# A change to a kernel

A Trainium2 kernel in raw Bass. Each change is traced through the code before it is run; then its result is given, and at the end why.

## The inputs

From the reference program:

~~~python
kernel_name = 'mk_decoder_postln_d2_seqx_r8_702ef8'
~~~

The reference program's inputs, by name, type and shape:

~~~text
x: float32 [16, 100, 128]
ctx_1024: float32 [16, 1444, 128]
_lenS2: int32 [16]
L0_attn_decay: float32 [128]
L0_attn_Wr: float32 [128, 128]
L0_attn_br: float32 [128]
L0_attn_Wg: float32 [128, 128]
L0_attn_bg: float32 [128]
L0_attn_Wo: float32 [128, 128]
L0_attn_bo: float32 [128]
L0_attn_ln_w: float32 [128]
L0_attn_ln_b: float32 [128]
L0_xattn_Wq: float32 [128, 1024]
L0_xattn_Wk: float32 [128, 1024]
L0_xattn_Wv: float32 [128, 1024]
L0_xattn_Wo: float32 [1024, 128]
L0_xattn_q_norm_w: float32 [64]
L0_xattn_k_norm_w: float32 [64]
L0_ffn_router_weight: float32 [8, 128]
L0_ffn_router_bias: float32 [8]
L0_ffn_gate_up_proj: float32 [8, 128, 512]
L0_ffn_gate_up_bias: float32 [8, 512]
L0_ffn_down_proj: float32 [8, 256, 128]
L0_ffn_down_bias: float32 [8, 128]
L1_attn_Wq: float32 [128, 128]
L1_attn_bq: float32 [128]
L1_attn_Wk: float32 [128, 128]
L1_attn_bk: float32 [128]
L1_attn_Wv: float32 [128, 128]
L1_attn_bv: float32 [128]
L1_attn_Wo: float32 [128, 128]
L1_attn_bo: float32 [128]
L1_xattn_Wq: float32 [16, 128, 8]
L1_xattn_bq: float32 [16, 8]
L1_xattn_Wk: float32 [16, 128, 8]
L1_xattn_bk: float32 [16, 8]
L1_xattn_Wv: float32 [16, 128, 8]
L1_xattn_bv: float32 [16, 8]
L1_xattn_Wo: float32 [128, 128]
L1_xattn_bo: float32 [128]
L1_ffn_gate_w: float32 [128, 8]
L1_ffn_gate_b: float32 [8]
L1_ffn_W1: float32 [8, 128, 512]
L1_ffn_b1: float32 [8, 512]
L1_ffn_W2: float32 [8, 512, 128]
L1_ffn_b2: float32 [8, 128]
~~~

## The kernel

This version passes the check below. Parts that the changes do not touch are left out, as marked.

~~~python
from contextlib import ExitStack
import concourse.bass as bass
from concourse import mybir
ALU = mybir.AluOpType
ACT = mybir.ActivationFunctionType
F32 = mybir.dt.float32
BF16 = mybir.dt.bfloat16
F32R = mybir.dt.float32r
I32 = mybir.dt.int32
AX_X = mybir.AxisListType.X
B, L, D = 16, 100, 128
T = B * L
S = 1444
CH = 12
# ... lines 15 to 22 left out
STACK = 3 * 4 * HD1
# ... lines 24 to 28 left out
def off(c):
    return SP_FULL * c + min(c, S % CH)
# ... lines 31 to 320 left out
def cross_attention_0(nc, k, ctxT_d, ctxN_d, x, xT, wq, wkq, wvo, ctx_in, ctx_high, ctx_low, wk_high, wk_low, ahead):
    NS = 2 * CH
    with Net(nc) as n:
# ... lines 324 to 346 left out
        ring = n.ps("ring", 4)
# ... lines 348 to 373 left out
        s_exp = n.sem("s_exp")
# ... lines 375 to 379 left out
        ITEMS = NS + 2
        TAIL_STEP, DEN_STEP = 3, 15
        TAIL_ITEM, DEN_ITEM = TAIL_STEP, DEN_STEP + 1
        item_of = [s + (s >= TAIL_STEP) + (s >= DEN_STEP) for s in range(NS)]
# ... lines 384 to 387 left out
        norms_at = [[] for s in range(NS)]
        for i in range(NS):
            norms_at[FIRST_NORM + i * 3 // 4].append(i)
        def unit(b, i):
            if isinstance(b, int) and b >= B - 1 and i > 0 or isinstance(b, int) and b >= B:
                return UNITS * B + (1 if b == B - 1 else 2)  - 1
            return UNITS * (b + 1) + i - 1
        def twice(b, i):
            return 3 if isinstance(b, int) and b == -1 and i == 8 else 1
        before = [("q", 1), ("q", 2)] + [("k", s) for s in range(8)] + [("t", 3), ("t", 4)]
        for s in range(8, NS):
# ... lines 399 to 401 left out
        def norm_bank(j, s):
            return pvb if isinstance(j, int) and j == 0 and s % 2 else knb
        block = n.ctx.enter_context(nc.Block())
        @block.sync
        def _(sp):
# ... lines 407 to 420 left out
            with sp.Fori(0, (B - 2) // 2) as i:
                for u in range(2):
                    sp.wait_ge(s_ctx_low, 2 * i + u + 1)
                    load_turned(2 * i + u + 2)
                    sp.wait_ge(s_pv, NS * (2 * i + u + 1))
# ... lines 426 to 434 left out
        def _(pe):
            def key_norm_unit(j, u, s):
                c = s // 2
                if not (isinstance(j, int) and j == 0):
                    pe.wait_ge(s_sq, NS * j + s)
                elif s >= 2:
                    pe.wait_ge(s_sq, s - 1)
                at, heads = slice(off(c), off(c) + rows(c)), slice(512 * (s % 2), 512 * (s % 2) + 512)
# ... lines 443 to 446 left out
            def qbank(b, i):
                if not (isinstance(b, int) and b == -1 and i == 1):
# ... lines 449 to 476 left out
            def slot(b, i):
                if not (isinstance(b, int) and b == 0 and i < 2):
                    pe.wait_ge(s_free, ITEMS * b + i - 1)
                return 2 * (i % 2)
            def den_item(b, i, half, done):
                r = slot(b, i)
                pe.wait_ge(s_acc, done)
                for a in range(2):
                    t = pe.matmul(ring[:, r + a, 0:4 * L], k["ones"][0:SP_MAX, :],
                                  acc[half][:, a * 4 * L:(a + 1) * 4 * L], start=True, stop=True)
                t.then_inc(s_item, 1)
            def score(b, u, s):
# ... lines 489 to 492 left out
                for a in range(2):
                    at = slice(off(c), off(c) + rows(c))
                    heads = slice(half * HALF + a * 4 * L, half * HALF + (a + 1) * 4 * L)
                    dst = ring[0:rows(c), r + a, 0:4 * L]
# ... lines 497 to 499 left out
                t.then_inc(s_item, 2 if isinstance(b, int) and b == 0 and s == TAIL_STEP - 1 else 1)
            def weigh(b, u, s):
                c = s % CH
                if c == 0 and not (isinstance(b, int) and b == 0 and s == 0):
                    pe.wait_ge(s_oraw, 2 * b + s // CH)
                pe.wait_ge(s_exp, NS * b + s + 1)
# ... lines 506 to 510 left out
            def batch(b, u, nth, prep=True, tail=True):
                for s in range(NS):
                    if s == TAIL_STEP and tail:
                        den_item(b, TAIL_ITEM, 1, NS * b)
                    if s == DEN_STEP:
                        den_item(b, DEN_ITEM, 0, NS * b + CH)
# ... lines 517 to 524 left out
                    elif tail:
                        weigh(b - 1, 1 - u, NS - LAG + s)
# ... lines 527 to 545 left out
            for s in range(NS - LAG, NS):
                weigh(B - 1, 1, s)
            den_item(B, 0, 1, NS * B)
            out_unit(B, 0, 1, 2 * B)
        @block.scalar
        def _(act):
            def keep_high(j, u):
                act.wait_ge(s_ctx_in, 16 * j)
                if not (isinstance(j, int) and j < 2):
# ... lines 555 to 560 left out
            def square(j, s):
                r = rows(s // 2)
                act.wait_ge(s_kn, NS * j + s + 1)
                if not (isinstance(j, int) and j == 0 and s < 2):
                    act.wait_ge(s_ss, NS * j + s - 1)
# ... lines 566 to 570 left out
            def key_root(j):
                act.wait_ge(s_ss, NS * (j + 1))
                act.activation(ksd[:, :, :].rearrange("p c h -> p (c h)"), kss[:, :, :].rearrange("p c h -> p (c h)"),
                               ACT.Sqrt, bias=k["eps"][0:SP_MAX, 0:1], scale=1.0 / HD0).then_inc(s_ksd, 1)
            def batch(b, u, nth, prep=True, tail=True):
                for s in range(NS):
# ... lines 577 to 583 left out
                    act.activation(p[s % 4][0:r, :], p[s % 4][0:r, :], ACT.Exp,
                                   bias=bias[u][0:r, c:c + 1]).then_inc(s_exp, 1)
# ... lines 586 to 605 left out
        def _(pool):
# ... lines 607 to 610 left out
            def take_tokens(j):
                if not (isinstance(j, int) and j == 0):
# ... lines 613 to 617 left out
            def batch(b, u, nth, prep=True, tail=True):
                for s in range(NS):
# ... lines 620 to 629 left out
                    if c == 1:
                        if not (isinstance(b, int) and b == 0):
                            pool.wait_ge(s_item, ITEMS * b + TAIL_ITEM + 1 if half else ITEMS * (b - 1) + DEN_ITEM + 1)
                        pool.wait_ge(s_exp, NS * b + s + 1)
                        pool.tensor_tensor(acc[half][0:r, :], p[(s - 1) % 4][0:r, :], p[s % 4][0:r, :],
                                           ALU.add).then_inc(s_acc, 2)
                    else:
                        pool.wait_ge(s_exp, NS * b + s + 1)
                        pool.wait_ge(s_acc, NS * b + s)
# ... lines 639 to 644 left out
        def _(dve):
            def sum_squares(j, s):
                r = rows(s // 2)
                dve.wait_ge(s_sq, NS * j + s + 1)
# ... lines 649 to 682 left out
            def scale_scores(b, u, s):
# ... lines 684 to 688 left out
                if not (isinstance(b, int) and b == 0 and s < 4):
                    dve.wait_ge(s_pv, NS * b + s - 3)
                    dve.wait_ge(s_acc, NS * b + s - 3)
                scale = krs[u][0:r, c, 8 * half:8 * half + 8].rearrange("p (a h) -> p a h", a=2)
                dve.tensor_tensor(p[s % 4][0:r, :].rearrange("p (a h l) -> p a h l", a=2, h=4),
                                  ring[0:r, 2 * (i % 2):2 * (i % 2) + 2, 0:4 * L].rearrange("p a (h l) -> p a h l", h=4),
                                  scale.unsqueeze(3).to_broadcast([r, 2, 4, L]), ALU.mult)\
                   .then_inc(s_free, 2 if isinstance(b, int) and b == 0 and s == TAIL_STEP - 1 else 1)
            def take_bias(j, u):
                if not (isinstance(j, int) and j < 2):
                    dve.wait_ge(s_exp, NS * (j - 1))
                dve.tensor_scalar(bias[u][:, :], k["mask_bias"][:, bass.ds(j, 1), :].rearrange("p b c -> p (b c)"),
                                  0.0, None, ALU.add).then_inc(s_bias, 1)
            def take_sums(b, half):
                dve.wait_ge(s_pv, NS * b + CH * (half + 1))
                dve.tensor_copy(oraw[:, :].rearrange("p (a n) -> p a n", a=2), pvb[:, :, 0:4 * L]).then_inc(s_oraw, 1)
            def take_softmax_sums(b, i):
                dve.wait_ge(s_item, ITEMS * b + i + 1)
                r = 2 * (i % 2)
                dve.tensor_copy(rden[:, :].rearrange("p (a n) -> p a n", a=2), ring[:, r:r + 2, 0:4 * L])\
# ... lines 709 to 717 left out
            def batch(b, u, nth, prep=True, tail=True):
                for s in range(NS):
# ... lines 720 to 879 left out
def experts(nc, tag, k, x, x_high, x_low, w_high, w_low, b_up, w_down, b_downT, shareT, pick, gated):
# ... lines 881 to 883 left out
    with Net(nc) as n:
# ... lines 885 to 904 left out
        SLOTS = 4 // products
# ... lines 906 to 912 left out
        def first(g, e=0, m=1):
            return isinstance(g, int) and g == 0 and e < m
        @block.tensor
        def _(pe):
# ... lines 917 to 921 left out
            def ups(g, e):
                for j in range(chunks):
                    u = chunks * e + j
                    if not first(g, u, SLOTS):
                        if gated:
                            pe.wait_ge(s_gate, U * g + u + 1 - SLOTS)
                            pe.wait_ge(s_up, U * g + u + 1 - SLOTS)
                        else:
                            pe.wait_ge(s_hid, U * g + u + 1 - SLOTS)
                    for v in range(products):
                        dst = banks[:, products * (u % SLOTS) + v, 0:N]
# ... lines 933 to 1204 left out
def cross_attention_1(nc, k, ctxT_d, x, xT, ahead):
    NS = 2 * CH
    SLOTS = 3
    LAG = 2
    TILES = -(-HEADS * L // D)
    THIRDS = [(off(0), off(4)), (off(4), off(8)), (off(8), S)]
    with Net(nc) as n:
# ... lines 1212 to 1214 left out
        kstack = [n.sb(f"c1_kstack{u}", [D, 4, S], F32R) for u in range(2)]
# ... lines 1216 to 1218 left out
        qbias = n.sb("c1_qbias", [STACK, 4])
        qall = n.sb("c1_qall", [STACK, 4, L])
        qparts = n.sb("c1_qparts", [STACK, 4, L], F32R)
        qstack = [n.sb(f"c1_qstack{u}", [STACK + 1, TILES * D], F32R) for u in range(2)]
# ... lines 1223 to 1231 left out
        ring = n.ps("c1_ring", SLOTS)
        pvb = n.ps("c1_pvb", 1)
        denb = n.ps("c1_denb", 1)
        aux = n.ps("c1_aux", SLOTS)
# ... lines 1236 to 1248 left out
        s_score = n.sem("c1_s_score")
        s_exp = n.sem("c1_s_exp")
# ... lines 1251 to 1257 left out
        def unit(b, i):
            if isinstance(b, int) and b >= B - 1:
                return UNITS * B + b - (B - 1)
            return UNITS * (b + 1) + i
        def twice(b, i):
            return 2 if isinstance(b, int) and b <= 0 and i == TAIL - 1 else 1
# ... lines 1264 to 1274 left out
            batch(B - 1, 1, 0, prep=False)
        def planned(s, prep, tail):
            for i in plan.get(s, []):
                if tail if i == TAIL else prep:
                    yield i
        @block.sync
        def _(sp):
            def load(b, u):
                sp.dma_start(ctxT[u][:, :], ctxT_d[bass.ds(b, 1), :, :].rearrange("b d s -> (b d) s"))\
                  .then_inc(s_ctx[u], 16)
            def stack_keys(b, u):
                sp.wait_ge(s_ufree, unit(b - 1, 3))
                for g in range(4):
                    for part, src in enumerate((khigh, khigh, klow)):
                        sp.dma_start(kstack[u][32 * part:32 * part + 32, g, :].bitcast(F32),
                                     src[32 * g:32 * g + 32, :].bitcast(F32)).then_inc(s_stack, 16)
            def send_row(b, u):
                sp.wait_ge(s_ufree, unit(b - 1, TURN) + 1)
                sp.dma_start(qstack[u][STACK:STACK + 1, :].bitcast(F32).rearrange("a (t p) -> a t p", t=TILES),
                             neg[:, :].bitcast(F32)).then_inc(s_row, 16)
            load(0, 0)
            load(1, 1)
            stack_keys(0, 0)
            for dst, src in ahead:
                sp.dma_start(dst, src).then_inc(s_ahead, 16)
            send_row(0, 0)
            with sp.Fori(0, (B - 2) // 2) as i:
                for u in range(2):
                    b = 2 * i + u
                    sp.wait_ge(s_unit, unit(b - 1, TAIL))
                    load(b + 2, u)
                    stack_keys(b + 1, 1 - u)
                    send_row(b + 1, 1 - u)
            stack_keys(B - 1, 1)
            send_row(B - 1, 1)
            sp.wait_ge(s_ahead, 16 * len(ahead))
        @block.tensor
        def _(pe):
            def do(b, u, i):
                before = unit(b, i)
                last = isinstance(b, int) and b >= B - 1
                if last:
                    pe.wait_ge(s_ufree, before)
                elif not (isinstance(b, int) and b == -1 and i < SLOTS):
                    pe.wait_ge(s_ufree, before + 1 - SLOTS)
                bank = i % SLOTS
                if i < 3:
                    lo, hi = THIRDS[i]
                    t = pe.matmul(aux[:, bank, 0:hi - lo], k["wk2"][:, :], ctxT[u][:, lo:hi], start=True, stop=True)
                elif i == 3:
                    tokens = xT[:, bass.ds((b + 1) * L, L)]
                    for g in range(4):
                        pe.matmul(aux[0:STACK, bank, g * L:(g + 1) * L], k["wq2_thrice"][:, g, :], tokens,
                                  start=True, stop=True)
                    t = pe.matmul(aux[:, bank, 4 * L:5 * L], k["wq2"][:, :], tokens, start=True, stop=True)
                elif i < TAIL:
                    for a in range(4):
                        c = 4 * (i - 4) + a
                        t = pe.matmul(aux[0:rows(c), bank, a * D:(a + 1) * D], ctxT[u][:, off(c):off(c) + rows(c)],
                                      k["wv2"][:, :], start=True, stop=True)
                elif i == TAIL:
                    pe.wait_ge(s_cat, b)
                    t = pe.matmul(aux[0:L, bank, 0:D], cat[:, :], k["wo2T"][:, :], start=True, stop=True)
                elif i < TURN:
                    t_, part = (i - MAXIMA) // 3, (i - MAXIMA) % 3
                    lo, hi = THIRDS[part]
                    if i == MAXIMA:
                        pe.wait_ge(s_k16, b + 2)
                        pe.wait_ge(s_q16, b + 2)
                    m = min(D, HEADS * L - t_ * D)
                    t = pe.matmul(aux[0:m, bank, 0:hi - lo], q16[:, t_ * D:t_ * D + m], k16[:, lo:hi],
                                  start=True, stop=True)
                else:
                    pe.wait_ge(s_neg, b + 2)
                    t = pe.transpose(aux[0:TILES, bank, 0:D], negmx[:, :], k["ident"][:, :])
                t.then_inc(s_unit, twice(b, i))
            def score(b, u, s):
                half, c = s // CH, s % CH
                r = rows(c)
                if s == 0:
# ... lines 1355 to 1366 stand in the diff
                if c == 0 and not (isinstance(b, int) and b == 0):
                    pe.wait_ge(s_take, 2 * b + half - 1)
                pe.wait_ge(s_exp, 2 * (NS * b + s + 1))
                st, sp_ = c == 0, c == CH - 1
                for a in range(2):
                    g = 2 * half + a
                    pe.matmul(pvb[32 * g:32 * g + 32, 0, 0:4 * L], v[u][0:r, c, 32 * g:32 * g + 32],
                              p[s % 4][0:r, a * 4 * L:(a + 1) * 4 * L], start=st, stop=sp_)
                for a in range(2):
                    q = (2 * half + a + 2) % 4
                    t = pe.matmul(denb[32 * q:32 * q + 32, 0, 0:4 * L], k["ones"][0:r, 0:32],
                                  p[s % 4][0:r, a * 4 * L:(a + 1) * 4 * L], start=st, stop=sp_)
                t.then_inc(s_pv, 1)
            def batch(b, u, nth, prep=True, tail=True):
                if prep:
                    pe.wait_ge(s_ctx[1 - u], 16 * nth)
                for s in range(NS):
                    units = list(planned(s, prep, tail))
                    first = max(0, len(units) - 2)
                    for i in units[:first]:
                        do(b, 1 - u, i)
                    score(b, u, s)
                    for i in units[first:first + 1]:
                        do(b, 1 - u, i)
                    if s >= LAG:
                        weigh(b, u, s - LAG)
                    elif tail:
                        weigh(b - 1, 1 - u, NS - LAG + s)
                    for i in units[first + 1:]:
                        do(b, 1 - u, i)
            pe.wait_ge(s_ctx[0], 16)
            for i in first_plan:
                do(-1, 0, i)
            pe.wait_ge(s_ones, 2)
            batches(pe, batch)
            for s in range(NS - LAG, NS):
                weigh(B - 1, 1, s)
            do(B, 0, TAIL)
        @block.scalar
        def _(act):
            def keep_high(b, i):
                if i == 0 and not (isinstance(b, int) and b == -1):
                    act.wait_ge(s_stack, 12 * 16 * (b + 1))
                    act.wait_ge(s_k16, b + 1)
                lo, hi = THIRDS[i]
                act.wait_ge(s_unit, unit(b, i) + 1)
                act.activation(khigh[:, lo:hi], aux[:, i % SLOTS, 0:hi - lo], ACT.Identity,
                               bias=k["bk2"][:, 0:1]).then_inc(s_high, 1)
            def keep_high_queries(b):
                act.wait_ge(s_ufree, unit(b, 3) + 1)
                if not (isinstance(b, int) and b == -1):
                    act.wait_ge(s_qstack, b + 1)
                act.activation(qparts[:, :, :], qall[:, :, :], ACT.Copy).then_inc(s_qhigh, 1)
            def narrow(b):
                act.wait_ge(s_ufree, unit(b, 3))
                act.wait_ge(s_high, 3 * (b + 2))
                act.activation(k16[:, :], khigh[:, :].bitcast(F32), ACT.Copy).then_inc(s_k16, 1)
            def batch(b, u, nth, prep=True, tail=True):
                for s in range(NS):
# ... lines 1426 to 1433 stand in the diff
                        keep_high(b, s)
                    if prep and s == 2:
                        keep_high_queries(b)
                        narrow(b)
            for i in range(3):
                keep_high(-1, i)
            keep_high_queries(-1)
            narrow(-1)
            batches(act, batch)
        @block.gpsimd
        def _(pool):
            def stack_queries(b, u):
                pool.wait_ge(s_ufree, unit(b, 3) + 1)
                if not (isinstance(b, int) and b == -1):
                    pool.wait_ge(s_neg, b + 1)
                pool.tensor_tensor(q16[:, :].rearrange("p (h l) -> p h l", h=HEADS), over_heads(k["head_of"][:, :], L),
                                   qT[:, :].unsqueeze(1).to_broadcast([D, HEADS, L]), ALU.mult).then_inc(s_q16, 1)
                pool.wait_ge(s_qhigh, b + 2)
                pool.wait_ge(s_q16, b + 2)
                low = slice(32, 64)
                pool.tensor_tensor(qparts[low, :, :], qall[low, :, :], qparts[low, :, :].bitcast(F32),
                                   ALU.subtract).then_inc(s_qlow, 1)
                pool.wait_ge(s_qlow, b + 2)
                for g in range(4):
                    t = pool.tensor_tensor(
                        qstack[u][0:STACK, 4 * g * L:4 * (g + 1) * L].rearrange("p (h l) -> p h l", h=4),
                        over_heads(k["head_in_four"][0:STACK, :], L),
                        qparts[:, g, :].bitcast(F32).unsqueeze(1).to_broadcast([STACK, 4, L]), ALU.mult)
                t.then_inc(s_qstack, 1)
            def batch(b, u, nth, prep=True, tail=True):
                if prep:
                    stack_queries(b, 1 - u)
            def set_ones(u):
                pool.memset(kstack[u][STACK:STACK + 1, :, :].bitcast(F32), 1.0).then_inc(s_ones, 1)
            set_ones(0)
            pool.wait_ge(s_ones, 1)
            stack_queries(-1, 0)
            pool.wait_ge(s_qstack, 1)
            set_ones(1)
            batches(pool, batch)
        @block.vector
        def _(dve):
            def take(b, u, i):
                dve.wait_ge(s_unit, unit(b, i) + 1)
                bank = aux[:, i % SLOTS, :]
                j = b + 1
                if i < 3:
                    lo, hi = THIRDS[i]
                    dve.wait_ge(s_high, 3 * j + i + 1)
                    dve.scalar_tensor_tensor(out=klow[:, lo:hi], in0=bank[:, 0:hi - lo], scalar=k["bk2"][:, 0:1],
                                             in1=khigh[:, lo:hi].bitcast(F32), op0=ALU.add,
                                             op1=ALU.subtract).then_inc(s_ufree, 1)
                elif i == 3:
                    if not (isinstance(b, int) and b == -1):
                        dve.wait_ge(s_q16, j)
                        dve.wait_ge(s_qlow, j)
                    dve.tensor_scalar(qT[:, :], bank[:, 4 * L:5 * L], k["bq2"][:, 0:1], HD1 ** -0.5, ALU.add, ALU.mult)
                    dve.scalar_tensor_tensor(out=qall[:, :, :], in0=bank[0:STACK, 0:4 * L].rearrange("p (g l) -> p g l", g=4),
                                             scalar=HD1 ** -0.5, in1=over_heads(qbias[:, :], L), op0=ALU.mult,
                                             op1=ALU.add).then_inc(s_ufree, 1)
                elif i < TAIL:
                    c = 4 * (i - 4)
                    r = rows(c)
                    dve.tensor_copy(v[u][0:r, c:c + 4, :].rearrange("p c d -> p (c d)"), bank[0:r, :])\
                       .then_inc(s_ufree, twice(b, i))
                elif i == TAIL:
                    xb = x[:, bass.ds(b - 1, 1), :].rearrange("l b d -> l (b d)")
                    dve.tensor_tensor(xb, xb, bank[0:L, 0:D], ALU.add).then_inc(s_ufree, 1)
                elif i < TURN:
                    t_, part = (i - MAXIMA) // 3, (i - MAXIMA) % 3
                    lo, hi = THIRDS[part]
                    m = min(D, HEADS * L - t_ * D)
                    dve.tensor_reduce(mx[0:m, t_, part:part + 1], bank[0:m, 0:hi - lo], AX_X,
                                      ALU.max).then_inc(s_ufree, 1)
                    if i == TURN - 1:
                        dve.wait_ge(s_ufree, unit(b, i) + 1)
                        dve.tensor_reduce(negmx[:, :], mx[:, :, :], AX_X, ALU.max, negate=True).then_inc(s_neg, 1)
                else:
                    if not (isinstance(b, int) and b == -1):
                        dve.wait_ge(s_row, 16 * j)
                    dve.tensor_copy(neg[:, :], bank[0:TILES, 0:D]).then_inc(s_ufree, 1)
            def take_half(b, half):
                lo = 64 * half
                for dst, src, at in ((own, pvb, lo), (own_den, denb, 64 - lo)):
                    dve.wait_ge(s_pv, NS * b + CH * (half + 1))
# ... lines 1519 to 1533 left out
            def batch(b, u, nth, prep=True, tail=True):
                for s in range(NS):
# ... lines 1536 to 1557 left out
def decoder(nc, a, out):
    with Net(nc) as n:
# ... lines 1560 to 1592 left out
        k["wq2_thrice"] = load("wq2_thrice", [D, 4, STACK])
        k["bq2_thrice"] = load("bq2_thrice", [STACK, 4])
# ... lines 1595 to 1746 left out
~~~

## The check

Each version is built for the chip and then run in the instruction-level simulator with its race detector on. The run must end, and the outputs must be finite and agree with the reference within bounds. A version can fail by a data race, a semaphore race, a deadlock, NaN or inf, wrong values, a read of memory that it has not written, or a refusal by the build. The simulator fills memory that was never written with NaN and refuses most reads of bytes that still belong to an earlier tile.

## Change 1, to the kernel above

~~~diff
--- before.py
+++ after.py
@@ -1355,12 +1355,13 @@
                     pe.wait_ge(s_row, 16 * (b + 1))
                     pe.wait_ge(s_stack, 12 * 16 * (b + 1))
                     pe.wait_ge(s_qstack, b + 1)
+                if not (isinstance(b, int) and b == 0 and s == 0):
+                    pe.wait_ge(s_exp, 2 * (NS * b + s) - 1)
                 for a in range(2):
                     g, i = 2 * half + a, 2 * s + a
-                    if not (isinstance(b, int) and b == 0 and i < SLOTS):
-                        pe.wait_ge(s_exp, 2 * NS * b + i + 1 - SLOTS)
-                    pe.matmul(ring[0:r, i % SLOTS, 0:4 * L], kstack[u][0:STACK + 1, g, off(c):off(c) + r],
-                                  qstack[u][:, 4 * g * L:4 * (g + 1) * L], start=True, stop=True).then_inc(s_score, 1)
+                    t = pe.matmul(ring[0:r, i % SLOTS, 0:4 * L], kstack[u][0:STACK + 1, g, off(c):off(c) + r],
+                                  qstack[u][:, 4 * g * L:4 * (g + 1) * L], start=True, stop=True)
+                t.then_inc(s_score, 1)
             def weigh(b, u, s):
                 half, c = s // CH, s % CH
                 r = rows(c)
@@ -1426,8 +1427,8 @@
                     r = rows(s % CH)
                     if not (isinstance(b, int) and b == 0 and s < 4):
                         act.wait_ge(s_pv, NS * b + s - 3)
+                    act.wait_ge(s_score, NS * b + s + 1)
                     for a in range(2):
-                        act.wait_ge(s_score, 2 * (NS * b + s) + a + 1)
                         act.activation(p[s % 4][0:r, a * 4 * L:(a + 1) * 4 * L], ring[0:r, (2 * s + a) % SLOTS, 0:4 * L],
                                        ACT.Exp).then_inc(s_exp, 1)
                     if prep and s < 3:
~~~

### Trace

1. Hunks.
 - Hunk 1a (PE, `score` of `cross_attention_1`): the per-matmul wait on `s_exp` becomes one wait per step, `s_exp >= 2 * (NS * b + s) - 1`, skipped only at b = 0, s = 0. It guards the three `ring` banks.
 - Hunk 1b: the increment of `s_score` moves from each matmul to the second one of the pair, held in `t`.
 - Hunk 2 (ACT, `batch`): the two waits `2 * (NS * b + s) + a + 1` become one, `s_score >= NS * b + s + 1`, before the loop over `a`.

2. Does the single `s_exp` wait cover both banks being overwritten? Bank is `i % SLOTS`, with i = 2s + a and SLOTS = 3. A batch has 48 indices, and 48 % 3 = 0, so bank numbering runs on across batches. Matmul i overwrites what Exp i-3 read.
 - b = 0, s = 0: i = 0, 1 use fresh banks 0, 1; no wait is needed.
 - s = 1: the wait is for 1. i = 2 takes fresh bank 2, and i = 3 takes bank 0, last read by Exp 0, which makes the count 1.
 - s = 2: the wait is for 3. i = 4, 5 take banks 1, 2, read by Exp 1 and Exp 2; count 3 covers both.
 - b = 5, s = 0: the wait is for 239. Global indices 240, 241 need Exps 237, 238, so count 239.
 - b = 15, s = 23: the wait is for 2*383 - 1 = 765; global indices 766, 767 need Exps 763, 764, count 765.
 In general the second matmul needs 2s - 1, exactly the value awaited, and the first needs one less.

3. Can PE write a bank that ACT is still reading? While ACT may be in Exp 2s+1 on bank (2s+1) % 3, `score(s+1)` writes banks (2s+2) % 3 and 2s % 3. With s = 4 these are banks 1 and 2, while Exp 9 reads bank 0. All three differ, and the engine-attached increment of Exp 8 has freed bank 2. No bank collision follows.

4. Is matmul a = 0 finished when ACT reads it? Only a = 1 increments now. The Trainium skill's TensorE page says that MATMULs start and complete in program order and that one increment on the last of them is sound. Both matmuls stand on PE in sequence, and `t` after the loop is the a = 1 instruction. Exp 2s and Exp 2s+1 both sit behind count NS*b + s + 1. At b = 0, s = 0 that is 1; at b = 5, s = 0 it is 121, after 120 earlier steps; at the last step it is 384 = 24*16. One increment per step makes each of these counts exact.

5. Does the coarser handshake close a cycle? PE at `score(s)` needs Exp 2s-2, the first Exp of ACT step s-1. That needs `s_score` >= s, given by `score(s-1)`, already issued. It also needs `s_pv >= NS*b + (s-1) - 3`, hence weighings 0 to s-5; PE has issued those up to s-3 by then. The old a = 1 matmul already waited for the same Exp, with only the a = 0 matmul in between, so no PE work that ACT needs has moved behind this wait. `keep_high(b, s-2)`, which ACT passes before step s-1, waits for a unit from `do`; the placement of those units is in left-out lines, but the old a = 1 wait already demanded the same ACT progress at the same point in PE's order. ACT's first Exp now also needs the second matmul of its own step, whose `s_exp` wait is only for the preceding step's first Exp. For s = 1: Exp 2 waits for matmul 3, which waits for Exp 0. The chain descends.

6. Do the `p` slots keep their guards? `act.wait_ge(s_pv, NS * b + s - 3)` stays ahead of both Exps, so `weigh(s-4)` has read slot s % 4. `weigh` still waits for `s_exp >= 2 * (NS * b + s + 1)`, and each Exp still increments once, so both halves of `p` are complete.

7. Do operand buffers depend on the old `s_score` counts? `stack_queries` waits on `s_ufree` for unit 3, and `stack_keys` and `send_row` wait on `s_ufree` too. These follow PE units of `do`, issued after the previous batch's scores, and matmuls complete in order. None of these waits reads `s_score`. The left-out DVE lines 1519 to 1557 cannot be checked for a reader of it; the printed waiters on it are all converted.

8. Could different increments meet one wait? `s_score` is raised only by PE in order, `s_exp` only by ACT in order. The new thresholds are reached by one definite increment each. Shapes, operands, PSUM output partitions and start/stop flags are unchanged; each matmul still writes 4*L = 400 columns of one bank, below 512.

9. Weighing: the riskiest new access is the a = 1 matmul overwriting the bank of Exp 2s-2; `pe.wait_ge(s_exp, 2 * (NS * b + s) - 1)` closes it exactly. The read of the a = 0 score behind the joint increment is closed by TensorE's completion order. The remaining doubt is an unseen user of `s_score`. The forecast is a pass, with somewhat less overlap between PE and ACT.

Verdict before the run: it passes the check (chance of passing: 95 in 100).

### Result

The version passed the check.

## Why change 1 passed

A near version failed with a data race:

~~~text
PsumBankConflict: PSUM bank conflict (core 0): Activation READ(c1_ring) and the earlier PE WRITE(c1_ring) both use PSUM bank 0, partitions 0-31, and nothing orders them: the earlier instruction is PE instruction #5839 and engine Activation is only synchronized with PE instructions through #5836.
Prior Instruction I-7602 :  PE Matmult out=[dt.float32@c1_ring_set:[[1536, 121], [1, 400]]] in=[dt.float32r@c1_qstack0_set+400:[[1664, 97], [1, 400]], dt.float32r@c1_kstack0_set+1565:[[5776, 97], [1, 121]]] start_tensor_calc=True stop_tensor_calc=True tile_size=(128, 128) tile_position=(0, 0)  update:S[c1_s_score]++1
[cut]
~~~

From that version to this one:

~~~diff
--- before.py
+++ after.py
@@ -1356,5 +1356,5 @@
                     pe.wait_ge(s_stack, 12 * 16 * (b + 1))
                     pe.wait_ge(s_qstack, b + 1)
-                if not (isinstance(b, int) and b == 0 and s < 2):
+                if not (isinstance(b, int) and b == 0 and s == 0):
                     pe.wait_ge(s_exp, 2 * (NS * b + s) - 1)
                 for a in range(2):
~~~

The easiest place to break was the first reuse of a `ring` bank. `ring` has `SLOTS` = 3 banks and each step fills two, so step 0 takes banks 0 and 1, and step 1 takes bank 2 and then bank 0, which Exp 0 reads. The wait at b = 0, s = 1 is `pe.wait_ge(s_exp, 2 * (NS * b + s) - 1)`, that is 1, exactly Exp 0's completion.

The near version skipped it with `s < 2`. Its message names the matmul with `c1_qstack0_set+400` and `c1_kstack0_set+1565`. The row of 5776 is 4 * 1444, and 1565 = 1444 + 121, so g = 1 and c = 1. That is s = 1, a = 1, i = 3, bank 0, the bank reported. The Activation read is likely Exp 0: its `s_score` wait reaches only step 0's matmuls, which fits "only synchronized with PE instructions through #5836".

From s = 1 on the wait covers both banks. In the other direction one increment per pair suffices, since the Trainium skill's TensorE page has MATMULs complete in program order. The deciding rule, one PSUM bank and quadrant not used by two engines unordered, stands in the skill's PSUM page and the message.

On a chip. No chip run of this version is shown, and a pass in the simulator leaves that open.

The trace in hindsight. The forecast was right. Step 2 decided it: at s = 1 the wait is for 1, and i = 3 on bank 0 needs Exp 0. Step 4 closed the joint increment. Recounted: 2*120 - 1 = 239 at b = 5, and 765 at the last step, both exact. Step 5 left the placement of the units and step 7 the DVE lines to left-out code; the simulator pass settles for this check that neither hides a deadlock or a reported race.

To carry over. When per-item waits on a ring of three banks are merged into one wait per pair, compute the first pair that reuses a bank and check that the start-up exemption ends before it; here that is step 1, not step 2.
